# A change to a kernel

A Trainium2 kernel in Tile for eight cores. Each change is traced through the code before it is run; then its result is given, and at the end why.

## The inputs

From the reference program:

~~~python
kernel_name = 'mk_adj_resnorm_d1_adj_r2_d3861d'
~~~

The reference program's inputs, by name, type and shape, before any split over the cores:

~~~text
x: bfloat16 [32, 256, 128]
adj: bfloat16 [32, 256, 256]
L0_gnn_w_se: bfloat16 [3, 128]
L0_gnn_b_se: bfloat16 [3]
L0_gnn_conv1_w: bfloat16 [128, 128, 1]
L0_gnn_bn1_g: bfloat16 [128]
L0_gnn_bn1_b: bfloat16 [128]
L0_gnn_bn1_m: bfloat16 [128]
L0_gnn_bn1_v: bfloat16 [128]
L0_gnn_conv2_w: bfloat16 [128, 128, 17]
L0_gnn_bn2_g: bfloat16 [128]
L0_gnn_bn2_b: bfloat16 [128]
L0_gnn_bn2_m: bfloat16 [128]
L0_gnn_bn2_v: bfloat16 [128]
L0_gnn_w_msg: bfloat16 [128, 128]
L0_gnn_b_msg: bfloat16 [128]
L0_gnn_w_ih: bfloat16 [384, 256]
L0_gnn_b_ih: bfloat16 [384]
L0_gnn_w_hh: bfloat16 [384, 128]
L0_gnn_b_hh: bfloat16 [384]
~~~

## The kernel

This version passes the check below.

~~~python
import concourse.bass as bass
import concourse.tile as tile
from concourse import mybir
from concourse.libnrt import PhysicalAddress, get_dma_mask_from_physical, logical_to_physical_core_id
from concourse.masks import make_identity
ACT = mybir.ActivationFunctionType
ALU = mybir.AluOpType
AX = mybir.AxisListType
BF = mybir.dt.bfloat16
F32 = mybir.dt.float32
I32 = mybir.dt.int32
NB, N, D, TAPS = 4, 256, 128, 17
T = NB * N
EPS = 1e-5
def input_shard_spec():
    eight = ("core_a", "core_b", "hbm")
    return {"x": (eight, None, None), "adj": (eight, None, None)}
def kernel(tc, ins, outs):
    nc = tc.nc
    I = {k.replace("L0_gnn_", ""): v for k, v in ins.items()}
    out = outs[0]
    ET = mybir.EngineType
    with (
        tc.sbuf_pool(name="sb", bufs=1) as P,
        tc.tile_pool(name="ps", bufs=1, space=bass.MemoryType.PSUM) as PS,
        nc.allow_non_contiguous_dma("bias columns"),
    ):
        y = P.tile([128, NB, 2, D], BF, name="y")
        gather = [P.tile([128, 8, 2 * D], BF, name=f"gather{b}") for b in range(NB)]
        with tc.manual_schedule(engines={ET.PE, ET.Activation, ET.DVE, ET.Pool, ET.SP}):
            compute(tc, nc, I, P, PS, y, gather, out)
def compute(tc, nc, I, P, PS, y, gather, out):
    V = nc.vector
    col = lambda a: a.rearrange("(g p) -> p g", p=128)
    cb = P.tile([128, 16], BF, name="cb")
    w2 = P.tile([128, D, TAPS], BF, name="w2")
    nc.sync.dma_start(out=w2[:, 0:64, :], in_=I["conv2_w"][:, 0:64, :])
    nc.scalar.dma_start(out=cb[:, 6:7], in_=col(I["bn1_b"]))
    xT = P.tile([128, T], BF, name="xT")
    nc.sync.dma_start_transpose(xT[:], I["x"].rearrange("b n d -> (b n) d"))
    w1T = P.tile([128, D], BF, name="w1T")
    nc.sync.dma_start_transpose(w1T[:], I["conv1_w"].rearrange("o i k -> o (i k)"))
    nc.scalar.dma_start(out=w2[:, 64:128, :], in_=I["conv2_w"][:, 64:128, :])
    ri = P.tile([128, 1], I32, name="ri")
    nc.gpsimd.iota(ri[:], [[0, 1]], base=0, channel_multiplier=1)
    wse3 = P.tile([128, 3], BF, name="wse3")
    nc.gpsimd.dma_start(out=cb[:, 0:1], in_=col(I["bn1_v"]))
    nc.gpsimd.dma_start(out=wse3[:], in_=I["w_se"].rearrange("c d -> d c"))
    nc.gpsimd.dma_start(out=cb[:, 2:3], in_=col(I["bn1_g"]))
    nc.gpsimd.dma_start(out=cb[:, 4:5], in_=col(I["bn1_m"]))
    ident = P.tile([128, 128], BF, name="ident")
    make_identity(nc, ident[:])
    nc.scalar.dma_start(out=cb[:, 1:2], in_=col(I["bn2_v"]))
    nc.scalar.dma_start(out=cb[:, 3:4], in_=col(I["bn2_g"]))
    bmsg = P.tile([128, D], BF, name="bmsg")
    nc.scalar.dma_start(out=bmsg[:], in_=I["b_msg"].rearrange("(r d) -> r d", r=1).broadcast_to([128, D]))
    wmT = P.tile([128, D], BF, name="wmT")
    nc.sync.dma_start_transpose(wmT[:], I["w_msg"][:, :])
    adjT = P.tile([128, 2, NB * N], BF, name="adjT")
    nc.sync.dma_start_transpose(adjT[:], I["adj"].rearrange("b n m -> (b n) m"))
    whT = P.tile([128, 3 * D], BF, name="whT")
    nc.sync.dma_start_transpose(whT[:], I["w_hh"][:, :])
    wiT = P.tile([128, 2, 3 * D], BF, name="wiT")
    nc.sync.dma_start_transpose(wiT[:], I["w_ih"][:, :])
    warm = P.tile([128, 512], BF, name="warm")
    V.memset(warm[:], -1.0)
    mhalf = P.tile([128, 2], F32, name="mhalf")
    nc.gpsimd.memset(mhalf[:], -0.5)
    leps = P.tile([128, 1], F32, name="leps")
    nc.gpsimd.memset(leps[:], (EPS / D) ** 0.5)
    wa = P.tile([1, 1], F32, name="wa")
    nc.scalar.activation(wa[:], warm[0:1, 0:1], ACT.Exp)
    wp = PS.tile([128, 512], F32, name="wp", tag="c", bufs=2)
    def spin(n, cols=512):
        for _ in range(n):
            nc.tensor.matmul(wp[:, 0:cols], warm[:, 0:128], warm[:, 0:cols], start=True, stop=True)
    spin(6)
    rm = P.tile([128, 1], I32, name="rm")
    V.tensor_single_scalar(rm[:], ri[:], 31, op=ALU.bitwise_and)
    rf = P.tile([128, 1], F32, name="rf")
    V.tensor_copy(rf[:], rm[:])
    K = P.tile([128, 16], F32, name="K")
    kc = lambda i: K[:, i : i + 1]
    isS, g2, g5, g8, g11, neg, loN, cN, t1, cM, oneM, isS2 = [kc(i) for i in range(12)]
    V.tensor_single_scalar(isS, rf[:], 2.5, op=ALU.is_lt)
    V.tensor_single_scalar(g2, rf[:], 2.5, op=ALU.is_gt)
    V.tensor_single_scalar(g5, rf[:], 5.5, op=ALU.is_gt)
    V.tensor_single_scalar(g8, rf[:], 8.5, op=ALU.is_gt)
    V.tensor_single_scalar(g11, rf[:], 11.5, op=ALU.is_gt)
    V.tensor_scalar(neg, isS, 1.0, None, op0=ALU.subtract)
    V.tensor_sub(loN, g5, g8)
    V.tensor_sub(oneM, g2, g8)
    V.tensor_scalar(isS2, isS, 2.0, None, op0=ALU.mult)
    V.scalar_tensor_tensor(t1, g5, -1.0, loN, op0=ALU.mult, op1=ALU.subtract)
    V.tensor_scalar(cN, t1, 1.0, None, op0=ALU.add)
    V.scalar_tensor_tensor(t1, g11, -2.0, g8, op0=ALU.mult, op1=ALU.add)
    V.tensor_add(cM, t1, isS2)
    b1 = P.tile([128, 1], F32, name="b1")
    wS = P.tile([128, 11, 3], BF, name="wS")
    V.tensor_copy(wS[:], wse3[:].unsqueeze(1).broadcast_to([128, 11, 3]))
    wSf = wS[:].rearrange("p a c -> p (a c)")
    sp = PS.tile([128, N], F32, name="sp", tag="g", bufs=4)
    for b in range(NB):
        nc.tensor.matmul(sp[32 * b : 32 * b + 32, :], wSf[:, 0:32], xT[:, b * N : (b + 1) * N], start=True, stop=True)
    ve = P.tile([128, 2], F32, name="ve")
    rs = P.tile([128, 2], F32, name="rs")
    sc = P.tile([128, 2], F32, name="sc")
    bb = P.tile([128, 2], F32, name="bb")
    def bn_scale(i):
        k = slice(i, i + 1)
        nc.gpsimd.tensor_scalar(ve[:, k], cb[:, k], EPS, None, op0=ALU.add)
        nc.gpsimd.tensor_tensor(rs[:, k], ve[:, k], mhalf[:, k], op=ALU.pow)
        nc.gpsimd.tensor_mul(sc[:, k], cb[:, 2 + i : 3 + i], rs[:, k])
    bn_scale(0)
    nc.gpsimd.tensor_mul(b1[:], cb[:, 4:5], sc[:, 0:1])
    nc.gpsimd.tensor_sub(b1[:], cb[:, 6:7], b1[:])
    nc.gpsimd.dma_start(out=cb[:, 5:6], in_=col(I["bn2_m"]))
    nc.gpsimd.dma_start(out=cb[:, 7:8], in_=col(I["bn2_b"]))
    cen = P.tile([128, 128], BF, name="cen")
    V.tensor_scalar(cen[:], ident[:], -1.0 / D, None, op0=ALU.add)
    cen2 = P.tile([128, 128], BF, name="cen2")
    V.tensor_scalar(cen2[:], cen[:], 2.0, None, op0=ALU.mult)
    cenm = P.tile([128, 128], BF, name="cenm")
    V.tensor_scalar(cenm[:], cen[:], -1.0, None, op0=ALU.mult)
    h = P.tile([128, NB, 2, N // 2], BF, name="h")
    hp = []
    for i in range(2):
        p = PS.tile([128, 512], F32, name="p1", tag="g", bufs=4)
        nc.tensor.matmul(p[:], w1T[:], xT[:, i * 512 : (i + 1) * 512], start=True, stop=True)
        hp.append(p)
    def conv1_out(i):
        nc.scalar.activation(h[:, 2 * i : 2 * i + 2].rearrange("p b c j -> p b j c"), hp[i][:].rearrange("p (b j c) -> p b j c", b=2, c=2), ACT.Relu, bias=b1[:], scale=sc[:, 0:1])
    conv1_out(0)
    conv1_out(1)
    sb = P.tile([128, N], BF, name="sbf")
    V.tensor_copy(sb[:], sp[:])
    u = P.tile([128, N], BF, name="u")
    V.tensor_scalar(u[:], sb[:], neg, isS, op0=ALU.mult, op1=ALU.add)
    pq = P.tile([128, N], F32, name="pq")
    V.tensor_mul(pq[:], u[:], sb[:])
    fh = P.tile([128, N], BF, name="fh")
    tn = P.tile([128, N], F32, name="tn")
    tm = P.tile([128, N], F32, name="tm")
    bn_scale(1)
    nc.gpsimd.tensor_scalar(tm[:], pq[:], g11, oneM, op0=ALU.mult, op1=ALU.add)
    nc.gpsimd.tensor_mul(bb[:, 1:2], cb[:, 5:6], sc[:, 1:2])
    nc.gpsimd.tensor_sub(bb[:, 1:2], cb[:, 7:8], bb[:, 1:2])
    nc.gpsimd.dma_start(out=cb[:, 8:11], in_=col(I["b_ih"]))
    nc.gpsimd.dma_start(out=cb[:, 11:14], in_=col(I["b_hh"]))
    gb = P.tile([128, 4], F32, name="gb")
    def gate_bias():
        nc.gpsimd.tensor_add(gb[:, 0:2], cb[:, 8:10], cb[:, 11:13])
        nc.gpsimd.tensor_scalar(gb[:, 1:2], gb[:, 1:2], -1.0, None, op0=ALU.mult)
        nc.gpsimd.tensor_copy(gb[:, 2:3], cb[:, 10:11])
        nc.gpsimd.tensor_copy(gb[:, 3:4], cb[:, 13:14])
    fn = P.tile([128, N], BF, name="fn")
    fm = P.tile([128, N], BF, name="fm")
    spin(1, 256)
    w2T = P.tile([128, TAPS, D], BF, name="w2T")
    wP = P.tile([128, 9, D], BF, name="wP")
    wQ = P.tile([128, 9, D], BF, name="wQ")
    hs = P.tile([128, NB, N // 2], BF, name="hs")
    taps = list(range(0, TAPS, 2)) + list(range(1, TAPS, 2))
    for g, (k0, kn) in enumerate(((0, 5), (5, 4), (9, 4), (13, 4))):
        p = PS.tile([128, 5, D], BF, name="pw", **(dict(tag="t", bufs=2) if g < 2 else dict(tag="g", bufs=4)))
        for k in range(k0, k0 + kn):
            nc.tensor.transpose(p[:, k - k0, :], w2[:, :, taps[k]], ident[:])
        if g < 2:
            V.tensor_copy(w2T[:, k0 : k0 + kn, :], p[:, 0:kn, :])
            if g == 0:
                V.tensor_add(hs[:, 0:2], h[:, 0:2, 0, :], h[:, 0:2, 1, :])
                V.tensor_copy(fh[:], pq[:])
        else:
            nc.scalar.copy(w2T[:, k0 : k0 + kn, :], p[:, 0:kn, :])
    V.tensor_scalar(tn[:], pq[:], loN, g8, op0=ALU.mult, op1=ALU.add)
    V.scalar_tensor_tensor(fm[:], fh[:], cM, tm[:], op0=ALU.mult, op1=ALU.add)
    V.scalar_tensor_tensor(fn[:], fh[:], cN, tn[:], op0=ALU.mult, op1=ALU.add)
    V.tensor_sub(wP[:, 0:4, :], w2T[:, 9:13, :], w2T[:, 0:4, :])
    V.tensor_sub(wP[:, 4:8, :], w2T[:, 13:17, :], w2T[:, 4:8, :])
    V.tensor_scalar(wP[:, 8, :], w2T[:, 8, :], -1.0, None, op0=ALU.mult)
    V.tensor_sub(wQ[:, 1:9, :], w2T[:, 9:17, :], w2T[:, 1:9, :])
    V.tensor_scalar(wQ[:, 0, :], w2T[:, 0, :], -1.0, None, op0=ALU.mult)
    xc = P.tile([128, T], BF, name="xc")
    conv_p = {}
    H = N // 2
    def conv2(b0, nb, part):
        bs = slice(b0, b0 + nb)
        if part == "T":
            conv_p[b0] = (PS.tile([128, nb, H], F32, name="pT", tag="c", bufs=2), PS.tile([128, 2, nb, H], F32, name="pPQ", tag="c", bufs=2))
        pT, pPQ = conv_p[b0]
        if part == "T":
            dst, w, src = pT[:], w2T, hs[:, bs, :]
        else:
            c = "PQ".index(part)
            dst, w, src = pPQ[:, c], (wP, wQ)[c], h[:, bs, 1 - c, :]
        for m in range(-4, 5):
            lo, hi = max(0, -m), min(H, H - m)
            nc.tensor.matmul(dst[:, :, lo:hi], w[:, m + 4, :], src[:, :, lo + m : hi + m], start=(part != "Q" and m == -4), stop=(m == 4), skip_group_check=True)
    tx = {}
    def conv_t(b0, nb):
        t = P.tile([128, nb, H], F32, name="tsb", bufs=2)
        nc.scalar.activation(t[:], conv_p[b0][0][:], ACT.Identity, bias=bb[:, 1:2], scale=sc[:, 1:2])
        tx[b0] = P.tile([128, 2, nb, H], F32, name="tx", bufs=2)
        xv = xT[:, b0 * N : (b0 + nb) * N].rearrange("p (b j c) -> p c b j", b=nb, c=2)
        nc.gpsimd.tensor_add(tx[b0][:], xv, t[:].unsqueeze(1).broadcast_to([128, 2, nb, H]))
    def conv_out(b0, nb):
        a = P.tile([128, 2, nb, H], F32, name="ca", bufs=2)
        V.scalar_tensor_tensor(a[:], conv_p[b0][1][:], sc[:, 1:2], tx[b0][:], op0=ALU.mult, op1=ALU.add)
        nc.scalar.activation(
            xc[:, b0 * N : (b0 + nb) * N].rearrange("p (b j c) -> p c b j", b=nb, c=2), a[:], ACT.Relu
        )
    msg = P.tile([128, 8, D], BF, name="msg")
    def messages():
        for i in range(2):
            p = PS.tile([128, 4, D], F32, name="pm", tag="t", bufs=2)
            nc.tensor.matmul(p[:], ident[:], bmsg[:].unsqueeze(1).broadcast_to([128, 4, D]), start=True, stop=False, skip_group_check=True)
            for c in range(4):
                k = 4 * i + c
                nc.tensor.matmul(p[:, c, :], xT[:, k * 128 : (k + 1) * 128], wmT[:], start=False, stop=True, skip_group_check=True)
            if i == 0:
                nc.scalar.activation(msg[:, 0:4, :], p[:], ACT.Relu)
            else:
                V.tensor_relu(msg[:, 4:8, :], p[:])
    xn = P.tile([128, T], BF, name="xn")
    am = P.tile([128, NB, 2, N], BF, name="am")
    def dist():
        ps = []
        for b in range(NB):
            p = PS.tile([128, 2, N], F32, name="pd", tag="g", bufs=4)
            ps.append(p)
        for mc in range(2):
            for b in range(NB):
                nc.tensor.matmul(
                    ps[b][:, mc, :],
                    fm[32 * b : 32 * b + 15, mc * 128 : (mc + 1) * 128],
                    fn[32 * b : 32 * b + 15, :],
                    start=True, stop=True,
                )
        for b in range(NB):
            e = P.tile([128, 2, N], BF, name="e", bufs=4)
            nc.scalar.activation(e[:], ps[b][:], ACT.Exp)
            V.tensor_mul(am[:, b], e[:], adjT[:, :, b * N : (b + 1) * N])
    def nmp(h):
        q = PS.tile([128, 2, N], F32, name="pn", tag="t", bufs=2)
        for i in range(2):
            b = 2 * h + i
            for mc in range(2):
                nc.tensor.matmul(q[:, i, :], msg[:, 2 * b + mc, :], am[:, b, mc, :], start=(i == 0 and mc == 0), stop=(mc == 1), skip_group_check=True)
        V.tensor_copy(xn[:, h * 512 : (h + 1) * 512], q[:].rearrange("p a n -> p (a n)"))
    G = lambda g: slice(g * D, (g + 1) * D)
    def mm(p, w, r, start, stop):
        nc.tensor.matmul(p, w, r, start=start, stop=stop, skip_group_check=True)
    class Piece:
        def __init__(self, b, c=None):
            self.b, self.c = b, c
            self.n = N if c is None else N // 2
            self.ts = slice(b * N, (b + 1) * N) if c is None else slice(b * N + c, (b + 1) * N, 2)
    def gru_pre(o):
        o.A = PS.tile([128, 2, o.n], F32, name="pA", tag="g", bufs=4)
        o.B = PS.tile([128, 2, o.n], F32, name="pB", tag="g", bufs=4)
        r, hn, gn, z = o.A[:, 0, :], o.A[:, 1, :], o.B[:, 0, :], o.B[:, 1, :]
        mm(r, whT[:, G(0)], xT[:, o.ts], True, False)
        mm(hn, whT[:, G(2)], xT[:, o.ts], False, True)
        mm(z, whT[:, G(1)], xT[:, o.ts], True, False)
        mm(r, wiT[:, 1, G(0)], xn[:, o.ts], False, False)
        mm(gn, wiT[:, 1, G(2)], xn[:, o.ts], False, False)
        mm(z, wiT[:, 1, G(1)], xn[:, o.ts], False, False)
    def gru_post(*os):
        for o in os:
            mm(o.A[:, 0, :], wiT[:, 0, G(0)], xc[:, o.ts], False, True)
        for o in os:
            mm(o.B[:, 1, :], wiT[:, 0, G(1)], xc[:, o.ts], False, True)
            mm(o.B[:, 0, :], wiT[:, 0, G(2)], xc[:, o.ts], False, True)
    def gate(*os):
        for o in os:
            o.r = P.tile([128, o.n], BF, name="r", bufs=2)
            nc.scalar.activation(o.r[:], o.A[:, 0, :], ACT.Sigmoid, bias=gb[:, 0:1])
        for o in os:
            o.z = P.tile([128, o.n], BF, name="omz", bufs=2)
            nc.scalar.activation(o.z[:], o.B[:, 1, :], ACT.Sigmoid, bias=gb[:, 1:2], scale=-1.0)
        for o in os:
            o.v = P.tile([128, o.n], F32, name="v", bufs=2)
            V.scalar_tensor_tensor(o.v[:], o.A[:, 1, :], gb[:, 3:4], o.r[:], op0=ALU.add, op1=ALU.mult)
        for o in os:
            V.tensor_add(o.v[:], o.B[:, 0, :], o.v[:])
    def cand(o):
        o.m = P.tile([128, o.n], BF, name="n", bufs=2)
        nc.scalar.activation(o.m[:], o.v[:], ACT.Tanh, bias=gb[:, 2:3])
    def early(o):
        o.w = P.tile([128, o.n], BF, name="w", bufs=2)
        V.tensor_mul(o.w[:], o.z[:], xT[:, o.ts])
    def late(o):
        o.t = P.tile([128, o.n], BF, name="tt", bufs=2)
        V.tensor_mul(o.t[:], o.z[:], o.m[:])
    def blend(o):
        d = P.tile([128, o.n], BF, name="d", bufs=2)
        V.tensor_sub(d[:], o.m[:], xT[:, o.ts])
        o.t = P.tile([128, o.n], BF, name="tt", bufs=2)
        V.tensor_mul(o.t[:], o.z[:], d[:])
    def ln_x(o):
        o.cs = range(2) if o.c is None else [o.c]
        o.q = PS.tile([128, len(o.cs), D], F32, name="py", tag="c" if o.b == 3 else "t", bufs=2)
        for i, c in enumerate(o.cs):
            nc.tensor.matmul(o.q[:, i, :], xT[:, o.b * N + c : (o.b + 1) * N : 2], cen2[:], start=(i == 0), stop=False, skip_group_check=True)
    def ln_w(o):
        nk = len(o.cs)
        for i in range(nk):
            nc.tensor.matmul(o.q[:, i, :], o.w[:, i::nk], cenm[:], start=False, stop=False, skip_group_check=True)
    def ln_t(o):
        nk = len(o.cs)
        for i in range(nk):
            nc.tensor.matmul(o.q[:, i, :], o.t[:, i::nk], cen[:], start=False, stop=True, skip_group_check=True)
    def ln_stat(o):
        nk = len(o.cs)
        ss = P.tile([128, nk], F32, name="ss", bufs=2)
        for i in range(nk):
            j = P.tile([128, D], BF, name="junk", bufs=2)
            nc.scalar.activation(j[:], o.q[:, i, :], ACT.Square, bias=leps[:], scale=D**-0.5, accum_out=ss[:, i : i + 1])
        o.g = P.tile([128, nk], F32, name="gl", bufs=2)
        nc.gpsimd.tensor_tensor(o.g[:], ss[:], mhalf[:, 0:nk], op=ALU.pow)
    def ln_out(o):
        if o.c is None:
            V.tensor_mul(y[:, o.b], o.q[:], o.g[:].unsqueeze(2).broadcast_to([128, 2, D]))
        else:
            V.tensor_scalar(y[:, o.b, o.c, :], o.q[:, 0, :], o.g[:], None, op0=ALU.mult)
    conv2(0, 2, "T")
    conv_t(0, 2)
    messages()
    dist()
    conv2(0, 2, "P")
    V.tensor_add(hs[:, 2:4], h[:, 2:4, 0, :], h[:, 2:4, 1, :])
    conv2(0, 2, "Q")
    gate_bias()
    nc.scalar.activation(wa[:], warm[0:1, 0:1], ACT.Sigmoid)
    conv_out(0, 2)
    nmp(0)
    nmp(1)
    with tc.collective(replica_groups=[list(range(8))], shared_outs=[g[:] for g in gather], sems=NB) as cc:
        out_v = out.rearrange("(r b) (p c) d -> b p r (c d)", r=8, c=2)
        def send(b, parts, sem):
            y_v = y[:, b].rearrange("p c d -> p (c d)")
            for arm in tc.SwitchCoreId([mybir.EngineType.Pool, mybir.EngineType.SP]):
                rank = arm.logical % 8
                phys = lambda r: logical_to_physical_core_id(arm.logical - rank + r, arm.node_id_4, trn_type="TRN2")
                masks = [get_dma_mask_from_physical(phys(r), phys(0)) for r in range(1, 8)]
                if rank:
                    root = PhysicalAddress.from_phys(phys(0), node_id=arm.node_id_4)
                    for i in range(parts):
                        cols = slice(i * 2 * D // parts, (i + 1) * 2 * D // parts)
                        cc.remote_dma(gather[b][:, rank, cols], y_v[:, cols], remote_sem=cc.sems[sem + i], pid=root.pnc, routing_id=root.rid, dma_engine_mask=masks[rank - 1])
                else:
                    if b == 0:
                        cc.wait_entry_barrier(synchronizes=[g[:] for g in gather])
                    inc = sum(bin(m).count("1") for m in masks)
                    nc.sync.dma_start(out=out_v[b, :, 0], in_=y_v)
                    for i in range(parts):
                        cc.wait_inc(cc.sems[sem + i], inc, acquire=[gather[b][:]])
                    nc.sync.dma_start(out=out_v[b, :, 1:8], in_=gather[b][:, 1:8, :])
        o0, o1, o2, o3 = (Piece(b) for b in range(NB))
        gru_pre(o0)
        gru_pre(o1)
        gru_post(o0, o1)
        gate(o0, o1)
        ln_x(o0)
        ln_x(o1)
        conv2(2, 1, "T")
        conv_t(2, 1)
        conv2(2, 1, "P")
        conv2(2, 1, "Q")
        cand(o0)
        cand(o1)
        blend(o0)
        conv_out(2, 1)
        blend(o1)
        gru_pre(o2)
        ln_t(o0)
        conv2(3, 1, "T")
        ln_stat(o0)
        gru_post(o2)
        gate(o2)
        conv_t(3, 1)
        ln_t(o1)
        ln_stat(o1)
        conv2(3, 1, "P")
        conv2(3, 1, "Q")
        ln_out(o0)
        send(0, 1, 0)
        cand(o2)
        conv_out(3, 1)
        blend(o2)
        ln_out(o1)
        send(1, 1, 1)
        gru_pre(o3)
        ln_x(o2)
        ln_x(o3)
        gru_post(o3)
        ln_t(o2)
        gate(o3)
        ln_stat(o2)
        early(o3)
        ln_w(o3)
        cand(o3)
        late(o3)
        ln_out(o2)
        send(2, 1, 2)
        ln_t(o3)
        ln_stat(o3)
        ln_out(o3)
        send(3, 1, 3)
~~~

## The check

Each version is built for the chip and then run in the instruction-level simulator with its race detector on. The run must end, and the outputs must be finite and agree with the reference within bounds. A version can fail by a data race, a semaphore race, a deadlock, NaN or inf, wrong values, a read of memory that it has not written, or a refusal by the build. The simulator fills memory that was never written with NaN and refuses most reads of bytes that still belong to an earlier tile. Tile gives a tile its slot at its first write; tiles of one tag take their slots in the order in which the code first writes them, while other ready work may be reordered; a deadlock over slots is found when the kernel is built.

## Change 1, to the kernel above

~~~diff
--- before.py
+++ after.py
@@ -33,23 +33,24 @@
     V = nc.vector
     col = lambda a: a.rearrange("(g p) -> p g", p=128)
     cb = P.tile([128, 16], BF, name="cb")
-    w2 = P.tile([128, D, TAPS], BF, name="w2")
-    nc.sync.dma_start(out=w2[:, 0:64, :], in_=I["conv2_w"][:, 0:64, :])
-    nc.scalar.dma_start(out=cb[:, 6:7], in_=col(I["bn1_b"]))
     xT = P.tile([128, T], BF, name="xT")
     nc.sync.dma_start_transpose(xT[:], I["x"].rearrange("b n d -> (b n) d"))
-    w1T = P.tile([128, D], BF, name="w1T")
-    nc.sync.dma_start_transpose(w1T[:], I["conv1_w"].rearrange("o i k -> o (i k)"))
-    nc.scalar.dma_start(out=w2[:, 64:128, :], in_=I["conv2_w"][:, 64:128, :])
+    wse3 = P.tile([128, 3], BF, name="wse3")
+    nc.scalar.dma_start(out=wse3[:], in_=I["w_se"].rearrange("c d -> d c"))
+    w2 = P.tile([128, D, TAPS], BF, name="w2")
+    for i in range(2):
+        nc.scalar.dma_start(out=w2[64 * i : 64 * i + 64], in_=I["conv2_w"][64 * i : 64 * i + 64])
+    w1 = P.tile([128, D], BF, name="w1")
+    nc.sync.dma_start(out=w1[:], in_=I["conv1_w"].rearrange("o i k -> o (i k)"))
+    nc.sync.dma_start(out=cb[:, 6:7], in_=col(I["bn1_b"]))
     ri = P.tile([128, 1], I32, name="ri")
     nc.gpsimd.iota(ri[:], [[0, 1]], base=0, channel_multiplier=1)
-    wse3 = P.tile([128, 3], BF, name="wse3")
     nc.gpsimd.dma_start(out=cb[:, 0:1], in_=col(I["bn1_v"]))
-    nc.gpsimd.dma_start(out=wse3[:], in_=I["w_se"].rearrange("c d -> d c"))
     nc.gpsimd.dma_start(out=cb[:, 2:3], in_=col(I["bn1_g"]))
     nc.gpsimd.dma_start(out=cb[:, 4:5], in_=col(I["bn1_m"]))
     ident = P.tile([128, 128], BF, name="ident")
     make_identity(nc, ident[:])
+    nc.gpsimd.dma_start(out=cb[:, 5:6], in_=col(I["bn2_m"]))
     nc.scalar.dma_start(out=cb[:, 1:2], in_=col(I["bn2_v"]))
     nc.scalar.dma_start(out=cb[:, 3:4], in_=col(I["bn2_g"]))
     bmsg = P.tile([128, D], BF, name="bmsg")
@@ -96,6 +97,10 @@
     V.scalar_tensor_tensor(t1, g11, -2.0, g8, op0=ALU.mult, op1=ALU.add)
     V.tensor_add(cM, t1, isS2)
     b1 = P.tile([128, 1], F32, name="b1")
+    p = PS.tile([128, D], BF, name="pw1", tag="c", bufs=2)
+    nc.tensor.transpose(p[:], w1[:], ident[:])
+    w1T = P.tile([128, D], BF, name="w1T")
+    V.tensor_copy(w1T[:], p[:])
     wS = P.tile([128, 11, 3], BF, name="wS")
     V.tensor_copy(wS[:], wse3[:].unsqueeze(1).broadcast_to([128, 11, 3]))
     wSf = wS[:].rearrange("p a c -> p (a c)")
@@ -114,7 +119,6 @@
     bn_scale(0)
     nc.gpsimd.tensor_mul(b1[:], cb[:, 4:5], sc[:, 0:1])
     nc.gpsimd.tensor_sub(b1[:], cb[:, 6:7], b1[:])
-    nc.gpsimd.dma_start(out=cb[:, 5:6], in_=col(I["bn2_m"]))
     nc.gpsimd.dma_start(out=cb[:, 7:8], in_=col(I["bn2_b"]))
     cen = P.tile([128, 128], BF, name="cen")
     V.tensor_scalar(cen[:], ident[:], -1.0 / D, None, op0=ALU.add)
@@ -130,14 +134,9 @@
         hp.append(p)
     def conv1_out(i):
         nc.scalar.activation(h[:, 2 * i : 2 * i + 2].rearrange("p b c j -> p b j c"), hp[i][:].rearrange("p (b j c) -> p b j c", b=2, c=2), ACT.Relu, bias=b1[:], scale=sc[:, 0:1])
-    conv1_out(0)
-    conv1_out(1)
     sb = P.tile([128, N], BF, name="sbf")
-    V.tensor_copy(sb[:], sp[:])
     u = P.tile([128, N], BF, name="u")
-    V.tensor_scalar(u[:], sb[:], neg, isS, op0=ALU.mult, op1=ALU.add)
     pq = P.tile([128, N], F32, name="pq")
-    V.tensor_mul(pq[:], u[:], sb[:])
     fh = P.tile([128, N], BF, name="fh")
     tn = P.tile([128, N], F32, name="tn")
     tm = P.tile([128, N], F32, name="tm")
@@ -155,23 +154,31 @@
         nc.gpsimd.tensor_copy(gb[:, 3:4], cb[:, 13:14])
     fn = P.tile([128, N], BF, name="fn")
     fm = P.tile([128, N], BF, name="fm")
-    spin(1, 256)
     w2T = P.tile([128, TAPS, D], BF, name="w2T")
     wP = P.tile([128, 9, D], BF, name="wP")
     wQ = P.tile([128, 9, D], BF, name="wQ")
     hs = P.tile([128, NB, N // 2], BF, name="hs")
-    taps = list(range(0, TAPS, 2)) + list(range(1, TAPS, 2))
-    for g, (k0, kn) in enumerate(((0, 5), (5, 4), (9, 4), (13, 4))):
-        p = PS.tile([128, 5, D], BF, name="pw", **(dict(tag="t", bufs=2) if g < 2 else dict(tag="g", bufs=4)))
-        for k in range(k0, k0 + kn):
-            nc.tensor.transpose(p[:, k - k0, :], w2[:, :, taps[k]], ident[:])
-        if g < 2:
-            V.tensor_copy(w2T[:, k0 : k0 + kn, :], p[:, 0:kn, :])
-            if g == 0:
-                V.tensor_add(hs[:, 0:2], h[:, 0:2, 0, :], h[:, 0:2, 1, :])
-                V.tensor_copy(fh[:], pq[:])
+    V.tensor_copy(sb[:], sp[:])
+    V.tensor_scalar(u[:], sb[:], neg, isS, op0=ALU.mult, op1=ALU.add)
+    for o in range(2):
+        oc = slice(64 * o, 64 * o + 64)
+        pe = PS.tile([128, 9, 64], BF, name="pwe", tag="t", bufs=2)
+        for k in range(9):
+            nc.tensor.transpose(pe[:, k, :], w2[oc, :, 2 * k], ident[oc, oc])
+        V.tensor_copy(w2T[:, 0:9, oc], pe[:])
+        if o == 0:
+            V.tensor_mul(pq[:], u[:], sb[:])
+        po = PS.tile([128, 8, 64], BF, name="pwo", tag="g", bufs=4)
+        for k in range(8):
+            nc.tensor.transpose(po[:, k, :], w2[oc, :, 2 * k + 1], ident[oc, oc])
+        if o == 0:
+            nc.scalar.copy(w2T[:, 9:17, oc], po[:])
+            conv1_out(0)
         else:
-            nc.scalar.copy(w2T[:, k0 : k0 + kn, :], p[:, 0:kn, :])
+            conv1_out(1)
+            nc.scalar.copy(w2T[:, 9:17, oc], po[:])
+    V.tensor_add(hs[:, 0:2], h[:, 0:2, 0, :], h[:, 0:2, 1, :])
+    V.tensor_copy(fh[:], pq[:])
     V.tensor_scalar(tn[:], pq[:], loN, g8, op0=ALU.mult, op1=ALU.add)
     V.scalar_tensor_tensor(fm[:], fh[:], cM, tm[:], op0=ALU.mult, op1=ALU.add)
     V.scalar_tensor_tensor(fn[:], fh[:], cN, tn[:], op0=ALU.mult, op1=ALU.add)
~~~

### Trace

1. The hunks, in order.
 - Hunk 1: the load of `w2` changes from two column halves on two queues to two partition halves (`w2[64 * i : 64 * i + 64]`) on the scalar queue. `wse3` moves from the gpsimd queue to the scalar queue. `conv1_w` is loaded plainly into a new `w1` instead of through a transposing DMA into `w1T`. `cb[:, 6:7]` moves to sync. `cb[:, 5:6]` moves earlier on gpsimd.
 - Hunk 2: new PSUM tile `pw1`, tag "c"; a PE transpose of `w1`; a DVE copy to `w1T`.
 - Hunk 3: the old `cb[:, 5:6]` load goes.
 - Hunk 4: `conv1_out(0)`, `conv1_out(1)`, the copy to `sb`, and the writes of `u` and `pq` are taken away here.
 - Hunk 5: `spin(1, 256)` goes. The four `pw` groups become two `pwe` tiles (tag "t") and two `pwo` tiles (tag "g"). The writes of `sb`, `u`, `pq`, both `conv1_out` calls, the `hs` add and the `fh` copy are placed in or around the new loop.

2. Hunk 1, loads. Is every byte of `w2` written before the transposes? Rows 0:64 for i=0 and 64:128 for i=1, all 128 x 17 columns each, so the tile is covered. `cb` columns 0 to 7 each still have one load: 0, 2, 4, 5, 7 on gpsimd, 1 and 3 on scalar, 6 on sync. `cb[:, 5:6]` is first read in `nc.gpsimd.tensor_mul(bb[:, 1:2], cb[:, 5:6], sc[:, 1:2])`, after its load in the text. `wse3` is written above `V.tensor_copy(wS[:], ...)`. These are covered.

3. Transposing DMAs. `xT`, `wmT`, `adjT`, `whT` and `wiT` all stay on sync, one stream, so removing the `w1T` one adds no second transposing stream of the kind the Trainium skill's DMA page warns about.

4. Hunk 2, `pw1`. The input `w1` is [o, i], so the PE transpose gives [i, o], which is what the transposing DMA gave. The output is bf16 like the input: 128 contiguous elements, an even count, 256 bytes of one bank. `ident` is written by `make_identity` earlier in the text. Tag "c" has two slots: `wp` takes one, `pw1` the other. The next tiles of the tag are `pT` and `pPQ`. `wp` is last touched by `spin(6)`, since the only other call is deleted, and `pw1` is last read by `V.tensor_copy(w1T[:], p[:])`, so both slots are freed before `conv2(0, 2, "T")`. No cycle there.

5. Hunk 5, the transposes. For o=0, k=0: input `w2[0:64, :, 0]` is [64, 128] with step 17; identity `ident[0:64, 0:64]`; output `pe[:, 0, :]` is [128, 64]. For k=4, tap 8 goes to `pe[:, 4, :]`; for k=8, tap 16 to `pe[:, 8, :]`. Odd taps 1, ..., 15 go to `po[:, 0..7, :]`. Destinations are `w2T[:, 0:9, oc]` and `w2T[:, 9:17, oc]`, the same order as the removed `taps`. For o=1 the operands start at partition 64, and `ident[64:128, 64:128]` is an identity block with matching rows. `pe` is 9 x 64 x 2 = 1152 bytes and `po` 1024 bytes, each within a 2 KiB bank; each run of 64 is even and word-aligned.

6. Row tiles. o=0 uses array rows 0-63 and o=1 rows 64-127. Do two row tiles write one bank at once? `pe` of o=0 and of o=1 take the two "t" slots. In tag "g" the order is `sp`, `p1`, `p1`, `po`(0), `po`(1): four slots, so `po`(1) takes a freed slot and not the bank of the live `po`(0). Distinct banks.

7. Slot cycle on "g". `po`(1) follows `sp`, whose last reader is `V.tensor_copy(sb[:], sp[:])`. On DVE that copy stands ahead of the loop and depends only on the `sp` matmuls, which PE issued long before. ACT runs copy of `po`(0), `conv1_out(0)`, `conv1_out(1)`, copy of `po`(1); none of these waits on something behind it. `dist` then needs four "g" slots, all with readers placed earlier. No deadlock.

8. Hunk 4, the moved writes. For each, does a reader stand between the old and the new place? The lines left between are `bn_scale(1)`, then
 `nc.gpsimd.tensor_scalar(tm[:], pq[:], g11, oneM, op0=ALU.mult, op1=ALU.add)`,
 then the two `bb` lines, two DMAs and `gate_bias`'s definition. `h`, `sb` and `u` have no reader in that stretch. `pq` has one: the `tm` line.

9. Is that `tm` line moved too? Hunk 4 ends with the context line `tm = P.tile(...)`, at old line 143. Hunk 5 starts at old line 155 with `nc.gpsimd.tensor_copy(gb[:, 3:4], ...)`. The eleven lines 144 to 154 lie outside every hunk: `bn_scale(1)`, the `tm` line, two `bb` lines, two DMAs, `gb`, the `def`, and three lines of its body. So the read of `pq` stays where it was, while the only write, `V.tensor_mul(pq[:], u[:], sb[:])`, now runs under `if o == 0:` in the loop further down.

10. Does anything make Pool wait for that later write? Dependencies come from the access history in the order traced. At the `tm` line `pq` has no earlier writer, so there is no read-after-write edge. The later DVE write instead gets a write-after-read edge behind Pool's read. Hence Pool reads all 128 x 256 fp32 elements of `pq` before any write, on every schedule. `pq` is its own single-buffer tile, so no earlier tile's data legitimately stands in it. The bytes are unwritten.

11. The consequence: `tm` would be filled from never-written memory, NaN in the simulator, and goes through `V.scalar_tensor_tensor(fm[:], fh[:], cM, tm[:], ...)` into `dist`'s matmul and Exp. The read itself precedes any NaN in an output. How the builder treats a tile read ahead of its first write, which is also when it gets its slot, is not shown by the printed lines.

12. The other moves: `hs[:, 0:2]` now follows both `conv1_out` calls; `fh` follows the `pq` write; `tn`, `fm` and `fn` follow `fh`. These are in order.

13. Weighing. The only fault found is certain: the Pool read of `pq` stands ahead of its only write. It is met first as a read of memory never written; NaN downstream is the second face of the same fault. The forecast is a failure by an unwritten read.

Verdict before the run: it reads memory that it has not written, or goes out of bounds (chance of passing: 3 in 100).

### Result

The version read memory that it had not written, or went out of bounds.

~~~text
concourse.bass_interp.WorkerFailure: Worker process crashed during simulation: 1 (exit code 1), 2 (exit code 1), 3 (exit code 1), 4 (exit code 1), 5 (exit code 1), 6 (exit code 1), 7 (exit code 1), 8 (exit code 1)
Worker 1 raised RuntimeError: Attempt to read data for sbuf tensor pq_209 (id: 43) accessed memory that's uninitialized
(The other workers' errors are in this exception's `raised`, and on stderr.)
~~~

## Trying a fix

Steps 8 to 10 found it: `pq_209` in the message is the tile `pq`, which the unmoved Pool `tm` line reads ahead of its only write, now under `if o == 0:`. Worker 1 reports it; all eight crashed. The read has to follow that write.

~~~diff
--- before.py
+++ after.py
@@ -142,5 +142,4 @@
     tm = P.tile([128, N], F32, name="tm")
     bn_scale(1)
-    nc.gpsimd.tensor_scalar(tm[:], pq[:], g11, oneM, op0=ALU.mult, op1=ALU.add)
     nc.gpsimd.tensor_mul(bb[:, 1:2], cb[:, 5:6], sc[:, 1:2])
     nc.gpsimd.tensor_sub(bb[:, 1:2], cb[:, 7:8], bb[:, 1:2])
@@ -169,4 +168,5 @@
         if o == 0:
             V.tensor_mul(pq[:], u[:], sb[:])
+            nc.gpsimd.tensor_scalar(tm[:], pq[:], g11, oneM, op0=ALU.mult, op1=ALU.add)
         po = PS.tile([128, 8, 64], BF, name="pwo", tag="g", bufs=4)
         for k in range(8):
~~~

The Pool read now gets a read-after-write edge behind the `pq` multiply, and `fm` still follows `tm`. Pool computes `bb` and issues its two bias loads before waiting on DVE, and that multiply needs nothing later on Pool, so no cycle arises. No tile or byte is added. The remaining risk is a second fault in the split transposes that the stopped run hid; the bank and slot counts speak against one. Chance of passing: 90 in 100.

The patched version passed the check.

The pass confirms that `tm` only had to follow the `pq` multiply. The patch cures the fault with the one edge needed and keeps every line of the change; `bn_scale(1)`, the `bb` lines and the two bias loads stay where they were. The `tm` line now also stands behind the first `pe` copy on DVE, but that comes from where the change put the multiply. A place just above the `tn` line would serve as well. The patched version was not run on a chip.

## Why change 1 failed

The rule is that Tile builds its edges from the history of accesses in code order: a read traced before the only write of its tile has nothing to wait for, and the write can only be ordered behind it. It comes from Tile's access tracking and the message together. Before the change the multiply stood above the `tm` line, so the read had its edge. On a chip the failing order would feed leftover SBUF bytes into `tm`, hence into `fm` and the distance term; this follows from the code (not run).

The trace in hindsight. The forecast was right. Step 9 decided it, by placing the `tm` line between the two hunks, and step 10 gave the order that follows, with no edge from the later write. The message names `pq` but not the reader; the patched version, which moves only the `tm` line behind the multiply and passes, bears out both steps. The doubt at the end of step 11, how the builder treats "a tile read ahead of its first write", is settled: the build let it through and the simulator stopped at the read. The places examined in steps 4 to 7, the `pw1` slot, the row tiles and the "g" slots, stand unchanged in the patched version, which ran to the end in the simulator.

To carry over. When a change moves the only write of a tile further down, look in the unprinted stretch between the old and new place for every reader, on other engines too; under Tile a read traced before the write gets no edge to wait for it.
